# A change to a kernel

A Trainium2 kernel in raw Bass. Each change is traced through the code before it is run; then its result is given, and at the end why.

## The inputs

The reference program's inputs, by name, type and shape:

~~~text
x: float32 [4, 1024, 1024]
fside_BxSxS_0: float32 [4, 1024, 1024]
cond_512: float32 [4, 256]
L0_cond_w: float32 [1024]
L0_cond_u: float32 [1024]
L0_ffn_workspace: float32 [16, 1024]
L0_ffn_compete_w: float32 [16, 1024]
L0_ffn_compete_b: float32 [16]
L0_ffn_write_w: float32 [1024, 1024]
L0_ffn_write_b: float32 [1024]
L0_ffn_in_proj_w: float32 [3072, 1024]
L0_ffn_in_proj_b: float32 [3072]
L0_ffn_out_proj_w: float32 [1024, 1024]
L0_ffn_out_proj_b: float32 [1024]
L0_ffn_ig_w: float32 [1, 1024]
L0_ffn_ig_b: float32 [1]
L0_ffn_norm_pre_w: float32 [1024]
L0_ffn_norm_post_w: float32 [1024]
~~~

## The kernel

This version passes the check below. Parts that the changes do not touch are left out, as marked.

~~~python
import concourse.bass as bass
from concourse import mybir
from contextlib import ExitStack
fp32 = mybir.dt.float32
bf16 = mybir.dt.bfloat16
ALU = mybir.AluOpType
ACT = mybir.ActivationFunctionType
AXX = mybir.AxisListType.X
AXXY = mybir.AxisListType.XY
P = 128
B, T, C = 4, 1024, 1024
TD = 256
S, K = 16, 4
H = C // 64
NC = C // P
# ... lines 16 to 18 left out
HP = H // 2
Q = 4
TQ = T // Q
# ... lines 22 to 26 left out
def wait(eng, sem, count):
    if not (isinstance(count, int) and count <= 0):
        eng.wait_ge(sem, count)
# ... lines 30 to 40 left out
def build(nc, xT, kT, x, cond, w_cols, u_cols, work_t, cw_cols, npre_cols, npost_cols, cb_col, wr_T, wr_b, wq, wk_T,
          wv_T, bq_cols, bk_cols, bv_cols, wo_T, wo_b, npost, out):
    with ExitStack() as ctx:
        def sb(name, shape, dt=fp32):
            return ctx.enter_context(nc.sbuf_tensor(name, shape, dt))
        def sem(name):
            return ctx.enter_context(nc.semaphore(name))
# ... lines 48 to 50 left out
        xn_d = [nc.dram_tensor(f"x{t}_natural_scratch", [2 * B * T, C // 2], fp32).ap() for t in range(2)]
        rows_in = [sem(f"rows_in_{k}") for k in range(K)]
        xn_out = [[[sem(f"x{t}_natural_out_{pr}_{p}") for p in range(2)] for pr in range(2)] for t in range(2)]
        fold_ps, top_ok, idx_ok, sel_ok, e4_ok, w4_ok, xb_ok = (
            sem(v) for v in ("fold_ps", "top", "index", "sel", "e4", "w4", "Xb"))
# ... lines 56 to 78 left out
        def cut(at, n):
            return work[:, at:at + n]
# ... lines 81 to 88 left out
        weights = {"wr": (wr_T, [W0[:, 1024 * a:1024 * a + 1024] for a in range(8)]),
# ... lines 90 to 93 left out
        w_in = [[sem(f"weights_in_{i}_{a}") for a in range(8)] for i in range(3)]
        w_place = {"wr": 0, "wk": 1, "wv": 2, "wq": 0, "wo": 1}
        w_count = {"wr": (16, 48), "wk": (16, 48), "wv": (16, 32), "wq": (32, 64), "wo": (32, 64)}
        early = [(v, a) for v in ("wr", "wk", "wv") for a in range(8)]
        def send_weights(sp, v, a):
            sp.dma_start(weights[v][1][a], weights[v][0][:, a, :]).then_inc(w_in[w_place[v]][a], 16)
        def natural_stored(eng, t, m):
            if m >= 0:
                eng.wait_ge(xn_out[t][m // 16][m % 2], 16 * (m % 16 // 2 + 1))
        banks = [ctx.enter_context(nc.psum_tensor(f"bank{i}", [P, 2 * 512], fp32)) for i in range(4)]
# ... lines 104 to 107 left out
        cin = sem("const_in")
        c_id = sem("const_ident")
        c_dve = sem("const_dve")
        c_act = sem("const_act")
        hc_base, hc_dup, hc_in = (sem(f"head_const_{v}") for v in ("base", "dup", "in"))
# ... lines 113 to 123 left out
        def constants_sp(sp):
            sp.dma_start(kbuf[0], kT[0, :, :]).then_inc(k_in[0], 16)
            sp.dma_start(condb.rearrange("p (b d) -> p b d", b=B),
                         cond.rearrange("(o b) d -> o b d", o=1).broadcast_to([P, B, TD])).then_inc(cin, 16)
# ... lines 128 to 134 left out
        def constants_pool(pool):
# ... lines 136 to 141 left out
            for q in range(Q):
                nc.gpsimd.affine_select(out=fold[:], in_=fold[:], compare_op=ALU.not_equal, fill=1.0,
                                        base=-32 * q, pattern=[[0, 2], [-1, S]], channel_multiplier=1).then_inc(c_id, 1)
                pool.wait_ge(c_id, 5 + q)
        def constants_dve(dve):
# ... lines 147 to 157 left out
            step(nc.vector.tensor_reduce(small[:, 0:4], condb.rearrange("p (b d) -> p b d", b=B), AXX, ALU.add))
            step(nc.vector.tensor_tensor(cwz[:, :, 0:S], cwraw.rearrange("p (c s) -> p c s", c=NC),
                                         nprec[:].rearrange("p (c o) -> p c o", o=1).broadcast_to([P, NC, S]),
                                         ALU.mult))
            dve.wait_ge(c_act, 3)
            step(nc.vector.tensor_scalar(small[:, 8:12], small[:, 4:8], 1.0, None, ALU.add))
            step(nc.vector.reciprocal(small[:, 12:16], small[:, 8:12]))
            step(nc.vector.tensor_scalar(small[:, 16:20], small[:, 12:16], 0.5, 0.5, ALU.mult, ALU.add))
            step(nc.vector.tensor_scalar(small[:, 20:24], small[:, 12:16], 0.2, 0.8, ALU.mult, ALU.add))
            half = small[:, 16:20].rearrange("p (b o) -> p b o", o=1).broadcast_to([P, B, NC])
            g4 = small[:, 20:24].rearrange("p (b o) -> p b o", o=1).broadcast_to([P, B, NC])
            step(nc.vector.tensor_tensor(decay[:].rearrange("p (b c) -> p b c", b=B),
                                         wcol[:].rearrange("p (b c) -> p b c", b=B), half, ALU.mult))
            step(nc.vector.tensor_tensor(decay_ps.rearrange("p (b c) -> p b c", b=B),
                                         wcol[:].rearrange("p (b c) -> p b c", b=B), half, ALU.mult))
            step(nc.vector.tensor_tensor(decay2, decay[:], decay_ps, ALU.mult))
            step(nc.vector.tensor_copy(gain[:], g4))
        def head_constants_dve(dve):
            dve.wait_ge(c_id, 4)
            for q in range(B):
                nc.vector.memset(base[32 * q:32 * q + 32, 1:2], 2.0 * T * q + 0.25).then_inc(hc_base, 1)
            quarters = ident[:].rearrange("p (q r) -> p q r", q=Q)
            nc.vector.tensor_reduce(base[:, 0:1], quarters[:, :, S:32], AXXY, ALU.add).then_inc(hc_base, 1)
            dve.wait_ge(hc_base, B + 1)
            nc.vector.tensor_tensor(base[:, 0:1], base[:, 0:1], base[:, 1:2], ALU.add).then_inc(hc_dup, 1)
            for h in range(2):
                nc.vector.tensor_copy(dup[:, :, h, :], quarters[:, :, 0:S]).then_inc(hc_dup, 1)
            nc.vector.tensor_reduce(sumq[:, 0:32], ident[:].rearrange("p (q r) -> p r q", q=Q), AXX, ALU.add)\
                .then_inc(hc_base, 1)
            dve.wait_ge(hc_base, B + 2)
            nc.vector.tensor_copy(sumq[:, 32:P].rearrange("p (q r) -> p q r", q=Q - 1),
                                  sumq[:, 0:32].rearrange("p (o r) -> p o r", o=1).broadcast_to([P, Q - 1, 32]))\
                .then_inc(hc_dup, 1)
        def constants_act(act):
# ... lines 192 to 194 left out
            nc.scalar.activation(wcol[:], wcol[:], ACT.Exp, scale=-1.0).then_inc(c_act, 1)
# ... lines 196 to 198 left out
            nc.scalar.activation(small[:, 4:8], small[:, 0:4], ACT.Exp, scale=-1.0).then_inc(c_act, 1)
        HT = T // 2
        ev, od = slice(0, HT), slice(HT, T)
# ... lines 202 to 210 left out
        lgacc = cut1(17408, B * TQ).rearrange("p (b t) -> p b t", b=B)
        ps_num, ps_den, ps_nat = banks[0], banks[1], banks[2]
        ps_lg, ps_ss = banks[3][:, 0:TQ], banks[3][:, TQ:2 * TQ]
        head_sems, tail_sems = {}, {}
        def stage_sem(held, name):
            if name not in held:
                held[name] = sem(name)
            return held[name]
        def fold_logits(done):
            for q in range(Q):
                for b in (2, 3):
                    last = nc.tensor.matmul(fold_to[32 * b:32 * b + 32, q * TQ:(q + 1) * TQ], dup[:, q, :, :],
                                            lgacc[:, b, :], start=True, stop=True, skip_group_check=True)
            last.then_inc(done, 1)
        fold_to, lgfold = banks[3], cut(48640, T)
        def pair_rows(pr):
            return slice(64 * pr, 64 * pr + 64)
# ... lines 228 to 230 left out
        def top_index(dve, t, pr, logit):
# ... lines 232 to 235 left out
            for rows, to in ((slice(0, 64), slice(0, 64)),) if pr == 0 else \
                    ((slice(64, 96), slice(0, 32)), (slice(96, P), slice(32, 64))):
                nc.vector.tensor_scalar(gidx[pr][to, :], idx8[rows, 0:K], 2.0, base[rows, 0:1], ALU.mult, ALU.add)\
                    .then_inc(idx_ok, 1)
            nc.vector.tensor_scalar(top8[h, 8:12], top8[h, 0:4], cbcol[h, :], None, ALU.add).then_inc(sel_ok, 1)
# ... lines 241 to 263 left out
        def sum_rows(dve, t, pr, k):
# ... lines 265 to 270 left out
            else:
                dve.wait_ge(xb_ok, 2 * K * t + K * pr + k)
                nc.vector.scalar_tensor_tensor(Xb[h, :], rowsG[k][h, :], top8[h, 8 + k:9 + k], Xb[h, :],
                                               ALU.mult, ALU.add).then_inc(xb_ok, 1)
        x0_out = sem("x0_out")
# ... lines 276 to 279 left out
        sumk_ok, den_ok, guard_ok, l2_ok = csem("sumk_ok"), csem("den_ok"), csem("guard_ok"), csem("l2_ok")
        s_ok, y_ok, euv_used, num_ok = csem("s_ok"), csem("y_ok"), csem("euv_used"), csem("num_ok")
        x0_ok, sq_ok, nat_ok, nat_ev = csem("x0_ok"), csem("sq_ok"), csem("nat_ok"), csem("nat_ev")
        lg_ok, lg_ev = csem("lg_ok"), csem("lg_ev")
        rln_ok, rstd_ok, fold_in = csem("rln_ok"), csem("rstd_ok"), csem("fold_in")
        CH = C // 2
        XbT, t1, tsum, natk, natv, wsT = (
            [cut(24576 + at + 256 * pr, 256) for pr in range(2)] for at in (0, 512, 1024, 1536, 2304, 2816))
# ... lines 288 to 298 stand in the diff
        obias = lgT
        xTb = [cut(36864 + 1024 * p, 1024).rearrange("p (c t) -> p c t", c=NC) for p in range(2)]
        xT_in = [sem("xT_in_even"), sem("xT_in_odd")]
        xr = [cut(45184 + 1024 * p, C) for p in range(2)]
        xr_in = [sem("xr_in_even"), sem("xr_in_odd")]
        xn_tiles = [v.rearrange("(m p h) c -> m p (h c)", m=NT, h=2) for v in xn_d]
        def load_x(sp, t, b, tc, m, p):
            if t == 0:
# ... lines 307 to 314 left out
        def head(t):
            h = Parts()
            def hsem(name):
                return stage_sem(head_sems, f"head_{name}")
            c_in, st_s = hsem("constants_in"), hsem("bias_out")
            sc_ps = stage_sem(tail_sems, "tail_scores_ps")
            xbt_ps, xbt_ok, wr_ps, t1_ok, t2_ok = (hsem(x) for x in ("XbT_ps", "XbT", "write_ps", "t1", "t2"))
            ssq_ok, ln_ok, rs_ok, ws_ok, wst_ps = (hsem(x) for x in ("ssq", "ln", "rstd", "ws", "wsT_ps"))
# ... lines 323 to 329 stand in the diff
            psW = [banks[2 * pr][:, 512:768] for pr in range(2)]
            psV, psVT = psW, [banks[2 * pr][:, 768:1024] for pr in range(2)]
            psQ = [banks[2 * pr][:, 768:769] for pr in range(2)]
            psC = banks[1][:, 0:256]
            def wait_weights(eng, v, a):
                eng.wait_ge(w_in[w_place[v]][a], w_count[v][t])
            def prod(i):
                return banks[(0, 3)[i % 2]]
# ... lines 338 to 348 stand in the diff
                                 .rearrange("(o c) -> o c", o=1).broadcast_to([32, TQ])).then_inc(c_in, 16)
            def sp_program(sp):
                for a in range(8):
                    sp.wait_ge(wr_ps, 8 + a + 1)
                    send_weights(sp, "wq", a)
                for a in range(8):
                    sp.wait_ge(kk_ps, 8 + a + 1)
                    send_weights(sp, "wo", a)
                sp.wait_ge(ob_zero, 1)
                sp.dma_start(obias[0:S, :], wo_b.rearrange("(o c) -> o c", o=1).broadcast_to([S, C])).then_inc(ob_in, 16)
                sp.wait_ge(sb_ok, 1)
                for g in range(2):
                    sp.dma_start(sb_d[:, 4 * g:4 * g + 4, :].rearrange("b j s -> j b s"),
                                 brows[::32, P * g:P * g + P].rearrange("j (b s) -> j b s", b=B))\
                        .then_inc(st_s, 16)
                for pr in range(2):
                    for p in range(2):
                        sp.wait_ge(xn_out[t][pr][p], 16 * 8)
                sp.wait_ge(x0_out if t == 0 else x1T_out, 16 * NT)
                sp.wait_ge(st_s, 32)
                sp.dma_start(sbias.rearrange("p b x -> p (b x)"),
                             sb_d.rearrange("(o b) h r -> o (b h r)", o=1).broadcast_to([P, B * HS]))\
                    .then_inc(bias_in, 16)
# ... lines 372 to 377 stand in the diff
                    for q in range(Q):
                        last = nc.tensor.matmul(
                            ps[32 * q:32 * q + 32, :], xT[:, c, :], weights[name][1][c][:, TQ * q:TQ * q + TQ],
                            start=(c == 0), stop=(c == NC - 1), skip_group_check=True)
                    last.then_inc(done, 1)
            def unfold(ps, src, done):
                for j in range(2):
                    last = nc.tensor.transpose(ps[:, j * P:(j + 1) * P], src[:, j * P:(j + 1) * P], ident[:])
                last.then_inc(done, 1)
            def pe_columns(pe, pr):
                pe.wait_ge(xb_ok, 2 * K * t + K * pr + K)
                for j in range(4):
                    last = nc.tensor.transpose(psX[pr][:, j * P:(j + 1) * P], Xb[:, j * P:(j + 1) * P], ident[:])
                last.then_inc(xbt_ps, 1)
            def pe_write(pe, pr, at, to):
                if at == 0:
                    pe.wait_ge(xbt_ok, 2 * pr + 2)
                project(pe, psW[pr], XbT[pr], "wr", wr_ps, at, to)
            def pe_program(pe):
# ... lines 397 to 405 left out
                def values(pr, at, to):
                    if at == 0:
                        pe.wait_ge(ln_ok, pr + 1)
                    project(pe, psV[pr], wsT[pr], "wv", vv_ps, at, to)
# ... lines 410 to 431 left out
                for hp in range(HP):
                    r0 = 32 * (hp % 4)
                    last = nc.tensor.matmul(psC[r0:r0 + 1, hp // 4 * P:(hp // 4 + 1) * P], bqc[:, hp:hp + 1],
                                            kkz[:, hp, :, :], start=True, stop=True, skip_group_check=True)
                last.then_inc(sb_ps, 1)
                values_turned(1)
                pe.wait_ge(vv_ok, 4)
                for hp in range(HP):
                    ps = prod(hp)
                    wait_product(pe, hp - 2)
                    wait_weights(pe, "wq", hp)
                    for c in range(NC):
                        last = nc.tensor.matmul(ps[:, c * P:(c + 1) * P],
                                                weights["wq"][1][hp][:, c * P:(c + 1) * P], kkz[:, hp, :, :],
                                                start=True, stop=True)
# ... lines 447 to 469 stand in the diff
                                            start=(c == 0), stop=(c == NC - 1))
                last.then_inc(sc_ps, 1)
            def copy_product(eng, copy, i):
                eng.wait_ge(prod_ps, i + 1)
                copy(Amat[:, :, i, :].rearrange("p b (c r) -> p b c r", c=NC),
                     prod(i)[:, :].rearrange("p (c b r) -> p b c r", c=NC, b=B))\
                    .then_inc(ev_d if i % 2 else ev_a, 1)
            def pool_program(pool, used):
# ... lines 478 to 484 left out
                nc.gpsimd.memset(obias[:], 0.0).then_inc(ob_zero, 1)
            def act_columns(act, pr):
                act.wait_ge(xbt_ps, pr + 1)
                for half in range(2):
                    nc.scalar.activation(
                        XbT[pr][:, 4 * half:4 * half + 4, :].rearrange("p j (b s) -> p j b s", b=2),
                        psX[pr].rearrange("p (j b h s) -> p j b h s", j=4, b=B, h=2)[:, :, 2 * pr:2 * pr + 2, half, :],
                        ACT.Copy).then_inc(xbt_ok, 1)
            def act_program(act):
                def norm(pr):
# ... lines 495 to 498 left out
                    nc.scalar.activation(q[:, 1:2], psQ[pr], ACT.Ln, bias=tiny[:, 2:3], scale=1.0 / C)\
                        .then_inc(ln_ok, 1)
                    act.wait_ge(ln_ok, pr + 1)
                    nc.scalar.activation(q[:, 2:3], q[:, 1:2], ACT.Exp, scale=-0.5).then_inc(rs_ok, 1)
                def keys(pr):
                    act.wait_ge(kk_ps, NC * (pr + 1))
                    act.wait_ge(rs_ok, pr + 1)
                    nc.scalar.activation(natk[pr], psK[pr], ACT.Copy, scale=hstat[:, 4 * pr + 2:4 * pr + 3])\
                        .then_inc(kn_ok, 1)
                def values(pr):
                    act.wait_ge(vv_ps, NC * (pr + 1))
                    nc.scalar.activation(natv[pr], psV[pr], ACT.Copy, scale=hstat[:, 4 * pr + 2:4 * pr + 3])\
                        .then_inc(vn_ok, 1)
                top_exp(act, t, 1)
                norm(0)
# ... lines 514 to 522 stand in the diff
                values(0)
                keys(1)
# ... lines 525 to 534 stand in the diff
                dve.wait_ge(c_in, 16 * Q)
                if t == 0:
                    dve.wait_ge(hc_in, 16 * 9)
                for pr in range(2):
                    nc.vector.tensor_tensor(t1[pr], wbb, ws[:, 0 if t == 0 else pr, :], ALU.add).then_inc(t1_ok, 1)
                top_weights(dve, t, 1)
                def written(pr):
                    dve.wait_ge(wr_ps, NC * (pr + 1))
                    dve.wait_ge(t1_ok, pr + 1)
                    nc.vector.tensor_tensor(tsum[pr], psW[pr], t1[pr], ALU.add).then_inc(t2_ok, 1)
                    dve.wait_ge(wst_ps, pr + 1)
                    nc.vector.tensor_tensor(wsT[pr].rearrange("p (q j) x -> p j q x", q=Q),
                                            psN[pr].rearrange("p (j q x) -> p j q x", j=2, q=Q),
                                            npostc[:].rearrange("p (q j o) -> p j q o", q=Q, o=1)
                                            .broadcast_to([P, 2, Q, 32]), ALU.mult).then_inc(wsT_ok, 1)
                    dve.wait_ge(rs_ok, pr + 1)
                    if pr == 0:
                        dve.wait_ge(t1_ok, 2)
                    nc.vector.scalar_tensor_tensor(ws[:, pr, :], tsum[pr], hstat[:, 4 * pr + 2:4 * pr + 3], npq,
                                                   ALU.mult, ALU.mult).then_inc(ws_ok, 1)
                def spread(pr, ps, z, bias, have, done):
                    dve.wait_ge(have, pr + 1)
# ... lines 557 to 566 stand in the diff
                for k in range(K):
# ... lines 568 to 574 stand in the diff
                spread(1, psKT, kkz, bkc, kt_ps, kk_ok)
                dve.wait_ge(sb_ps, 1)
                nc.vector.tensor_copy(brows[:, 0:2 * P], psC).then_inc(sb_ok, 1)
                spread(1, psVT, vvz, bvc, vt_ps, vv_ok)
# ... lines 579 to 589 stand in the diff
            return h
        def stage1(nexth):
            with nc.Block() as block:
                @block.sync
                def _(sp):
                    def store_natural(n):
                        b, c = n // NC, n % NC
                        wait(sp, nat_ev, n + 1)
                        rows = xn_d[0].rearrange("(b u p h) c -> b h p u c", b=B, u=NC, h=2)
                        sp.dma_start(rows[b, c // 4, :, :, c % 4 * P:c % 4 * P + P],
                                     nst[n % 2].rearrange("p (u c) -> p u c", u=NC)).then_inc(xn_out[0][n // 16][n % 2], 16)
                    constants_sp(sp)
                    for n in range(NT):
# ... lines 603 to 607 left out
                        if n == 3:
                            sp.dma_start(npb, npost.rearrange("(o c) -> o c", o=1).broadcast_to([P, C])).then_inc(hc_in, 16)
                            for q in range(Q):
                                quarter, part = slice(TQ * q, TQ * q + TQ), slice(32 * q, 32 * q + 32)
# ... lines 612 to 614 left out
                        if 4 <= n < 28:
                            send_weights(sp, *early[n - 4])
                        if 20 <= n < 24:
                            q = n - 20
                            wait(sp, lg_ev, 2)
                            for b in range(2):
                                for e in range(2):
                                    to = 32 * b + S * e
                                    sp.dma_start(lgfold[to:to + S, TQ * q:TQ * q + TQ], lgacc[32 * q:32 * q + S, b, :])\
# ... lines 624 to 640 left out
                def _(act):
                    nc.scalar.preload_act_table_set("natural_log_exp_and_others")
                    constants_act(act)
                    for i in range(NT + 3):
                        if i < NT:
# ... lines 646 to 652 left out
                            nc.scalar.activation(r, r, ACT.Exp, scale=-1.0).then_inc(er_raw, 1)
                        if 0 <= i - 3 < NT:
# ... lines 655 to 657 left out
                            nc.scalar.activation(nst[n % 2], ps_nat[:, :], ACT.Copy).then_inc(nat_ev, 1)
                            if n % NC == NC - 1:
                                wait(act, lg_ok, n + 1)
                                wait(act, lg_ev, n // NC)
                                nc.scalar.activation(rstd, ps_ss, ACT.Ln, bias=tiny[:, 2:3], scale=1.0 / C)\
                                    .then_inc(rln_ok, 1)
                                wait(act, rln_ok, n // NC + 1)
                                nc.scalar.activation(rstd, rstd, ACT.Exp, scale=-0.5).then_inc(rstd_ok, 1)
                        if 0 <= i - 2 < NT:
                            n = i - 2
                            wait(act, s_ok, n + 1)
                            nc.scalar.activation(den[n % 2], den[n % 2], ACT.Exp, scale=-1.0).then_inc(y_ok, 1)
                            if n == NT - 1:
                                top_exp(act, 0, 0)
                        if i < NT:
# ... lines 673 to 679 left out
                            nc.scalar.activation(diag[i % 2], ident[:], ACT.Copy, scale=decay[:, i:i + 1])\
# ... lines 681 to 699 left out
                def _(dve):
                    constants_dve(dve)
                    def half(dst, src, d, done, x, y):
                        nc.vector.scalar_tensor_tensor(dst[:, x], src[:, y], d, src[:, x], ALU.mult, ALU.add)\
                            .then_inc(done, 1)
                    def forward(v, d2, done):
                        nc.vector.tensor_tensor_scan(v[:, od], d2, v[:, od], 0.0, ALU.mult, ALU.add).then_inc(done, 1)
                    def backward(v, d2, done):
                        back = v[:, ev][:, ::-1]
                        nc.vector.tensor_tensor_scan(back, d2, back, 0.0, ALU.mult, ALU.add).then_inc(done, 1)
# ... lines 710 to 717 left out
                    for n in range(NT + 1):
# ... lines 719 to 746 left out
                        if n > 0:
# ... lines 748 to 752 left out
                            scale = gain[:].rearrange("p b c -> p (b c)")[:, n - 1:n]
# ... lines 754 to 773 left out
                def _(pool):
# ... lines 775 to 792 left out
                    for i in range(1, NT + 2):
# ... lines 794 to 796 left out
                        if i > 1:
# ... lines 798 to 801 left out
                            nc.gpsimd.tensor_tensor(den[n % 2], den[n % 2], rbuf[n % 3], ALU.add).then_inc(s_ok, 1)
# ... lines 803 to 808 left out
                def _(pe):
                    pe.wait_ge(c_id, 8)
                    def add(ps, w, v, at, start):
                        n = v.shape[-1]
                        return nc.tensor.matmul(ps[:, at:at + n], w, v, start=start, stop=not start,
                                                skip_group_check=True)
                    for n in range(NT + 1):
                        p = n % 2
                        if n > 0:
                            g = gfv[1 - p]
                            wait(pe, gfv_ok, 2 * n)
                            add(ps_num, ident[:], g[:, ev], 0, False)
                            add(ps_num, ident[:], g[:, od], HT, False)
                            add(ps_num, diag[1 - p], g[:, HT:T - 1], 1, False)
                            add(ps_num, diag[1 - p], g[:, 1:HT], HT, False).then_inc(num_ok, 1)
                        if n < NT:
# ... lines 825 to 827 left out
                            add(ps_den, ident[:], gfk[:, ev], 0, True)
                            add(ps_den, ident[:], gfk[:, od], HT, True)
                            add(ps_den, diag[p], gfk[:, HT:T - 1], 1, False)
                            add(ps_den, diag[p], gfk[:, 1:HT], HT, False).then_inc(sumk_ok, 1)
                        if n > 0:
                            wait(pe, x0_ok, n)
                            wait(pe, nat_ev, n - 1)
                            for tc in range(NC):
                                last = nc.tensor.transpose(ps_nat[:, tc * P:(tc + 1) * P], x0T[:, tc * P:(tc + 1) * P],
                                                           ident[:])
                            last.then_inc(nat_ok, 1)
                        if n < NT:
                            wait(pe, euv_ok, n + 1)
                            wait(pe, x0_ok, n)
                            add(ps_num, ident[:], euv[p][:, ev], 0, True)
                            add(ps_num, ident[:], euv[p][:, od], HT, True).then_inc(euv_used, 1)
                        if n > 0:
# ... lines 845 to 848 left out
                            for ps, w, v in ((ps_lg, cwz[:, c, :], x0T), (ps_ss, sumsq_w[:], den[1 - p])):
                                for q in range(Q):
                                    last = nc.tensor.matmul(ps[32 * q:32 * q + 32, :], w, v[:, q * TQ:(q + 1) * TQ],
                                                            start=(c == 0 and ps is ps_lg), stop=(c == NC - 1),
                                                            skip_group_check=True)
                            last.then_inc(lg_ok, 1)
                    pe.wait_ge(lg_ev, B)
# ... lines 856 to 860 left out
        x1s = [cut(38912 + 1024 * i, 1024) for i in (0, 1)]
        y = cut(40960, C)
        sc = [cut(41984 + 256 * i, 256) for i in (0, 1)]
        att, attT = cut(42496, 256), cut(42752, 256)
        x1T, lp = cut(43008, C), cut(44032, P)
        lognat = [cut(44160 + P * i, P).rearrange("p (b h s) -> p b h s", b=B, h=2) for i in range(NC)]
        xo = [cut(43008, C), cut(44032, C)]
        junk = cut(47232, 512).bitcast(bf16)
        stat = sb("stat", [P, 8])
        mx, den16 = sb("mx", [P, H]), sb("den16", [P, H])
        def tail(t, nexth):
            first = t == 0
# ... lines 873 to 881 left out
            if first:
# ... lines 883 to 891 left out
            ps_s = [banks[0][:, 0:256], banks[0][:, 512:768]]
            ps_at, ps_l = banks[1][:, 0:256], banks[1][:, 512:640]
            ps_l2, ps_lt = banks[1][:, 640:672], banks[1][:, 768:768 + P]
            ps_o, ps_x = banks[2], banks[3]
            rcp, mxp = (den16[:], mx[:]) if first else (banks[3][:, 512:528], banks[3][:, 528:544])
# ... lines 897 to 902 left out
            def turned_to(m):
                return ps_lt if m < NT else (banks[1][:, 0:P], banks[2][:, 0:P], banks[2][:, 512:512 + P])[m - NT]
            def tiles(eng, body, lag):
                if first:
                    for n in range(NT + lag):
                        body(n, n % 2)
                else:
                    over_tiles(eng, body, lag)
            with nc.Block() as block:
                @block.sync
                def _(sp):
                    def store(m, p):
                        if first:
# ... lines 916 to 919 left out
                        elif isinstance(m, int) and m == NT - 2:
                            sp.wait_ge(last_fin, 1)
                            sp.dma_start(out[m, :, :], x1s[p]).then_inc(x1_out[p], 16)
                        elif isinstance(m, int) and m == NT - 1:
                            for h in range(2):
                                half = slice(CH * h, CH * h + CH)
# ... lines 926 to 930 left out
                    def load_residual(m, p):
                        if not (isinstance(m, int) and m < 2):
                            wait(sp, y_ok, m - 1)
                            load_rows(sp, t, m, p)
                        if not first:
                            wait(sp, fin, m - 1)
                            sp.dma_start(xo[p], x[m, :, :]).then_inc(xo_in[p], 16)
                    def step(b, tc, m, p):
                        if not (isinstance(m, int) and m < 2):
                            wait(sp, sc_ps, m - 1)
                            load_x(sp, t, b, tc, m, p)
                        if exists(m - 4):
# ... lines 943 to 949 stand in the diff
                            for tc in range(NC):
                                step(b, tc, b * NC + tc, tc % 2)
                        else:
                            with sp.Fori(0, NC // 2) as j:
                                for p in range(2):
                                    step(b, j * 2 + p, j * 2 + (b * NC + p), p)
                    if first:
                        wait(sp, sc_ps, NT)
# ... lines 958 to 972 left out
                def _(pe):
                    def scores(m, p, part):
# ... lines 975 to 978 left out
                        for c in range(4 * part, 4 * part + 4):
                            last = nc.tensor.matmul(ps_s[p], xTb[p][:, c, :], Amat[:, i, :, c * 32:c * 32 + 32],
                                                    start=(c == 0), stop=(c == NC - 1))
                        if part == 1:
                            last.then_inc(sc_ps, 1)
                    def body(m, p):
                        if exists(m + 1):
                            scores(m + 1, 1 - p, 0)
                        if exists(m):
                            wait(pe, att_ok, m + 1)
                            wait(pe, at_ev, m)
                            for k in range(2):
                                last = nc.tensor.transpose(ps_at[:, k * P:(k + 1) * P], att[:, k * P:(k + 1) * P],
                                                           ident[:])
                            last.then_inc(at_ps, 1)
                        if first and turns(m) and m < NT:
                            logits_turned(m)
                            if m == NT - 1:
                                nexth.pe_columns(pe, 0)
                        if exists(m + 1):
                            scores(m + 1, 1 - p, 1)
                        if exists(m):
# ... lines 1001 to 1006 stand in the diff
                                    for k in range(2):
                                        last = nc.tensor.matmul(ps_o[:, cols], attT[:, k * P:(k + 1) * P],
                                                                Bmat[k][:, i, cols], start=(k == 0), stop=(k == 1),
                                                                skip_group_check=True)
                                    last.then_inc(last_o, 1)
                            else:
                                for k in range(2):
                                    for h in range(2):
                                        cols = slice(512 * h, 512 * h + 512)
                                        last = nc.tensor.matmul(ps_o[:, cols], attT[:, k * P:(k + 1) * P],
                                                                Bmat[k][:, i, cols], start=(k == 0), stop=(k == 1),
                                                                skip_group_check=True)
                                last.then_inc(o_ps, 1)
                        if first and exists(m - 2):
                            logits_of(m - 2)
                        if first and exists(m - 1):
                            columns_of(m - 1, 1 - p)
                        if first and exists(m - 2):
# ... lines 1025 to 1031 left out
                    def logits_of(n):
# ... lines 1033 to 1035 left out
                        for c in range(NC):
                            q = c % Q
                            last = nc.tensor.matmul(ps_l[32 * q:32 * q + 32, :], cwz[:, c, :],
                                                    (x1T if n < NT - 1 else y)[:, c * P:(c + 1) * P],
                                                    start=(c < Q), stop=(c >= Q), skip_group_check=True)
                        last.then_inc(l_ps, 1)
                    def columns_of(n, p):
                        wait(pe, x1_ok, n + 1)
                        for c in range(NC):
                            last = nc.tensor.transpose(ps_x[:, c * P:(c + 1) * P], x1s[p][:, c * P:(c + 1) * P],
                                                       ident[:])
                        last.then_inc(xt_ps, 1)
# ... lines 1048 to 1051 left out
                    if first:
# ... lines 1053 to 1070 left out
                def _(dve):
                    def submax(m, p):
                        s3 = sc[p].rearrange("p (h s) -> p h s", h=H)
                        wait(dve, sc_ps, m + 1)
                        wait(dve, bias_in, 16 * (t + 1))
                        nc.vector.tensor_tensor(sc[p], ps_s[p], sbias[:, m // NC, :], ALU.add)\
# ... lines 1077 to 1080 left out
                        nc.vector.tensor_tensor(s3, s3,
                                                mxp.rearrange("p (h o) -> p h o", o=1).broadcast_to([P, H, S]),
                                                ALU.subtract).then_inc(sub_ok, 1)
                    def logits_natural(m, p):
                        if first and exists(m - 3):
# ... lines 1086 to 1092 left out
                    def residual(m, p):
                        if exists(m - 1):
# ... lines 1095 to 1098 left out
                            nc.vector.tensor_tensor(y, ps_o[:, :], xr[1 - p], ALU.add).then_inc(y_ok, 1)
                    def body(m, p):
                        if exists(m):
                            e3 = sc[p].rearrange("p (h s) -> p h s", h=H)
                            wait(dve, e_ok, m + 1)
                            nc.vector.tensor_reduce(den16[:], e3, AXX, ALU.add).then_inc(sum_ok, 1)
# ... lines 1105 to 1108 left out
                            nc.vector.tensor_tensor(att.rearrange("p (h s) -> p h s", h=H), e3,
                                                    rcp.rearrange("p (h o) -> p h o", o=1)
                                                    .broadcast_to([P, H, S]), ALU.mult).then_inc(att_ok, 1)
                        if first and m == NT:
# ... lines 1113 to 1118 left out
                        elif first and m == NT + 1:
                            wait(dve, xt_ps, NT)
                            nc.vector.tensor_copy(y[:, CH:C], ps_x[:, CH:C]).then_inc(xt_ev, 1)
# ... lines 1122 to 1129 left out
                        if exists(m - 1):
                            if not first and isinstance(m, int) and m == NT - 1:
# ... lines 1132 to 1137 left out
                                nc.vector.scalar_tensor_tensor(x1s[0], x1s[0], stat[:, 2:3], xo[0], ALU.mult, ALU.add)\
# ... lines 1139 to 1141 left out
                            if not first:
# ... lines 1143 to 1149 left out
                        if first and m == 25:
                            wait(dve, lt_ev, NC)
                            top_rows(dve, 1, 0, lgT)
                        if first and m == 26:
                            top_index(dve, 1, 0, lgT)
                        if first and m == 28:
                            top_weights(dve, 1, 0)
                        if first and m in (29, 30):
                            for k in (2 * m - 58, 2 * m - 57):
                                sum_rows(dve, 1, 0, k)
                    def last_rows(z):
                        wait(dve, xr_in[1], NT * 16)
                        for h in range(2):
                            half = slice(CH * h, CH * h + CH)
# ... lines 1164 to 1167 left out
                            nc.vector.tensor_tensor(y[:, half], ps_o[:, half], xr[1][:, half], ALU.add)\
# ... lines 1169 to 1177 left out
                        for h in range(2):
                            half = slice(CH * h, CH * h + CH)
                            nc.vector.scalar_tensor_tensor(z[:, half], z[:, half], stat[:, 2:3], xo[1][:, half],
                                                           ALU.mult, ALU.add).then_inc(last_fin, 1)
# ... lines 1182 to 1189 left out
                def _(act):
                    nc.scalar.preload_act_table_set("natural_log_exp_and_others")
                    def expo(m, p):
                        wait(act, sub_ok, m + 1)
                        nc.scalar.activation(sc[p], sc[p], ACT.Exp, scale=SCALE).then_inc(e_ok, 1)
                    def att_rows(m):
                        wait(act, at_ps, m + 1)
                        wait(act, o_ps, m)
                        nc.scalar.activation(attT, ps_at, ACT.Copy).then_inc(at_ev, 1)
# ... lines 1199 to 1204 left out
                    def norm(m):
# ... lines 1206 to 1208 left out
                        nc.scalar.activation(stat[:, 1:2], stat[:, 0:1], ACT.Ln, bias=tiny[:, 2:3],
                                             scale=1.0 / C).then_inc(ln_ok, 1)
                        wait(act, ln_ok, m + 1)
                        nc.scalar.activation(stat[:, 2:3], stat[:, 1:2], ACT.Exp, scale=-0.5).then_inc(rs_ok, 1)
                    def logit_parts(m):
                        wait(act, l_ps, m + 1)
                        nc.scalar.activation(lp, ps_l, ACT.Copy).then_inc(lp_ok, 1)
# ... lines 1216 to 1219 left out
                    def next_norm(m, p):
                        q = stat2[p]
                        wait(act, ssq2_ok, m + 1)
                        nc.scalar.activation(q[:, 1:2], q[:, 0:1], ACT.Ln, bias=tiny[:, 2:3],
                                             scale=1.0 / C).then_inc(ln2_ok, 1)
                        wait(act, ln2_ok, m + 1)
                        nc.scalar.activation(q[:, 2:3], q[:, 1:2], ACT.Exp, scale=-0.5).then_inc(rs2_ok, 1)
                    def columns(m):
                        wait(act, xt_ps, m + 1)
                        if m < NT - 1:
                            wait(act, l_ps, m)
                            wait(act, x1T_out, m * 16)
                            nc.scalar.activation(x1T, ps_x[:, :], ACT.Copy).then_inc(xt_ev, 1)
                        else:
                            nc.scalar.activation(y[:, 0:CH], ps_x[:, 0:CH], ACT.Copy).then_inc(xt_ev, 1)
# ... lines 1235 to 1268 left out
                    else:
                        for h in range(2):
# ... lines 1271 to 1274 left out
                            if h == 0:
                                act.wait_ge(last_sq, 1)
                                nc.scalar.activation(stat[:, 4:5], stat[:, 0:1], ACT.Identity, bias=tiny[:, 2:3],
                                                     scale=1.0 / C).then_inc(last_eps, 1)
                        act.wait_ge(last_sq, 2)
                        act.wait_ge(last_eps, 1)
                        nc.scalar.activation(stat[:, 3:4], stat[:, 1:2], ACT.Ln, bias=stat[:, 4:5],
                                             scale=1.0 / C).then_inc(ln_ok, 1)
                        wait(act, ln_ok, NT)
                        nc.scalar.activation(stat[:, 2:3], stat[:, 3:4], ACT.Exp, scale=-0.5).then_inc(rs_ok, 1)
                if first:
                    @block.gpsimd
                    def _(pool):
                        for s in head_sems.values():
                            pool.sem_clear(s)
                        nc.gpsimd.memset(cut(44160, NC * P), 0.0).then_inc(zero_ok, 1)
                        gather_rows(pool, 1, 0)
                        nexth.pool(pool, tail_sems.values())
                else:
                    @block.gpsimd
                    def _(pool):
                        def body(m, p):
# ... lines 1297 to 1300 left out
                            nc.gpsimd.tensor_tensor(x1s[p], x1s[p], xo[p], ALU.add).then_inc(fin, 1)
# ... lines 1302 to 1307 left out
def kernel(**inputs):
# ... lines 1309 to 1312 left out
    def cols(v, rep=1):
# ... lines 1314 to 1353 left out
~~~

## The check

Each version is built for the chip and then run in the instruction-level simulator with its race detector on. The run must end, and the outputs must be finite and agree with the reference within bounds. A version can fail by a data race, a semaphore race, a deadlock, NaN or inf, wrong values, a read of memory that it has not written, or a refusal by the build. The simulator fills memory that was never written with NaN and refuses most reads of bytes that still belong to an earlier tile. The race detector takes semaphore waits and drains, with what follows from them, as order. Queue order serves between TensorE's matmuls and transposes, except in the row-tile case below; on another engine it does not order a compute instruction's write after an earlier compute instruction's read, whatever the distance. It also counts as data races, when nothing orders them, two engines on one PSUM bank and 32-partition quadrant, reads included; two matmuls from different row tiles of one tiling mode into one bank and quadrant; and two Pool instructions in which different Q7 cores both read or both write the same 16 partitions, the cores being counted from each operand's start partition. A wait on an engine's compute instruction covers its earlier compute instructions. Most reads of SBUF or PSUM bytes last written under another tensor's name are refused, padding included.

## Change 1, to the kernel above

~~~diff
--- before.py
+++ after.py
@@ -288,11 +288,21 @@
         XbT, wsT = ([v.rearrange("p (c x) -> p c x", c=NC) for v in z] for z in (XbT, wsT))
         wbb = cut(24576 + 2048, 256)
         kkz = cut(40960, 1024).rearrange("p (h b s) -> p h b s", h=HP, b=B)
-        vvz = cut(44160, 1024).rearrange("p (h b s) -> p h b s", h=HP, b=B)
+        vvz = cut(44160, 512).rearrange("p (h r b s) -> p h r b s", h=HP, r=2, b=2)
         brows = cut(36864, CH)
         Amat = AM.rearrange("p (b h x) -> p b h x", b=B, h=HP)
         Bmat = [BM[:, 4096 * k:4096 * k + 4096].rearrange("p (b x) -> p b x", b=B) for k in range(2)]
-        groups = [(k, b) for b in range(B) for k in range(2)]
+        groups = [(k, r) for r in range(2) for k in range(2)]
+        Bodd = [cut(1024 * g, C) for g in range(4)]
+        brows_in = [[sem(f"B_rows_in_{r}_{e}") for e in range(2)] for r in range(2)]
+        def send_rows(sp, t, g, e):
+            k, r = groups[g]
+            sp.wait_ge(grp_odd, 4 * t + g + 1)
+            sp.wait_ge(grp_first if e else grp_second, 4 * t + g + 1)
+            for j in range(4):
+                rows = slice(32 * j + S * e, 32 * j + S * e + S)
+                sp.dma_start(Bmat[k][rows, 2 * r + 1 - e, :], Bodd[g][rows, :]).then_inc(brows_in[r][e], 16)
+        grp_odd, grp_first, grp_second = (sem(f"B_{v}") for v in ("odd", "first", "second"))
         sbias = sb("sbias", [P, B, HS])
         bias_in = sem("score_bias_in")
         x1T_out = sem("x1T_out")
@@ -323,7 +333,7 @@
             wsT_ok, kk_ps, kz, kk_ok, vv_ps, vv_ok = (hsem(x) for x in ("wsT", "kk_ps", "kkz0", "kk", "vv_ps", "vv"))
             ss_ps, kn_ok, vn_ok, kt_ps, vt_ps = (hsem(x) for x in ("ssq_ps", "kk_nat", "vv_nat", "kkT_ps", "vvT_ps"))
             prod_ps, ev_a, ev_d, sb_ps, sb_ok = (hsem(x) for x in ("prod_ps", "ev_act", "ev_dve", "sb_ps", "sb"))
-            grp_ps, grp_d, grp_a, ob_zero, ob_in = (hsem(x) for x in ("B_ps", "B_dve", "B_act", "bias_zero", "bias_in"))
+            grp_ps, ob_zero, ob_in = (hsem(x) for x in ("B_ps", "bias_zero", "bias_in"))
             psX = [banks[2 * pr][:, 0:512] for pr in range(2)]
             psN = [banks[2 * pr][:, 0:256] for pr in range(2)]
             psK, psKT = psN, [banks[2 * pr][:, 256:512] for pr in range(2)]
@@ -338,11 +348,8 @@
             def wait_product(eng, i):
                 if i >= 0:
                     eng.wait_ge(ev_d if i % 2 else ev_a, i // 2 + 1)
-            def group_bank(g):
-                return banks[1 + g % 3]
-            def wait_group(eng, g):
-                if g >= 0:
-                    eng.wait_ge(grp_a if g % 2 else grp_d, g // 2 + 1)
+            def group_bank(g, e):
+                return banks[(1, 2, 3, 0)[2 * (g % 2) + e]]
             def sp_write_bias(sp):
                 for q in range(Q):
                     sp.dma_start(wbb[32 * q:32 * q + 32, :], wr_b[TQ * q:TQ * q + TQ]
@@ -372,6 +379,8 @@
                 for m in range(2):
                     load_x(sp, t, 0, m, m, m)
                     load_rows(sp, t, m, m)
+                for g in range(2):
+                    send_rows(sp, t, g, 1)
             def project(pe, ps, xT, name, done, at, to):
                 for c in range(at, to):
                     wait_weights(pe, name, c)
@@ -447,23 +456,28 @@
                     last.then_inc(prod_ps, 1)
                 pe.wait_ge(vv_ok, 8)
                 pe.wait_ge(sb_ok, 1)
-                for g, (k, b) in enumerate(groups):
+                for g, (k, r) in enumerate(groups):
                     if g < 2:
                         for j in range(4):
                             wait_weights(pe, "wo", 4 * k + j)
-                    if g == 2:
+                    if g == 1:
+                        wait_product(pe, HP - 2)
                         wait_product(pe, HP - 1)
-                    wait_group(pe, g - 3)
+                    if g > 1:
+                        pe.wait_ge(grp_odd, 4 * t + g - 1)
+                        pe.wait_ge(grp_first, 4 * t + g - 1)
+                        pe.wait_ge(grp_second, 4 * t + g - 1)
                     for half in range(2):
                         cols = slice(CH * half, CH * half + CH)
                         for j in range(4):
-                            last = nc.tensor.matmul(group_bank(g)[32 * j:32 * j + 32, cols],
-                                                    vvz[:, 4 * k + j, b, :], weights["wo"][1][4 * k + j][:, cols],
-                                                    start=True, stop=True, skip_group_check=True)
-                    last.then_inc(grp_ps, 1)
-                wait_product(pe, HP - 2)
-                wait_product(pe, HP - 1)
+                            for e in range(2):
+                                rows = slice(64 * e, 64 * e + 64)
+                                last = nc.tensor.matmul(group_bank(g, e)[32 * j:32 * j + 32, cols],
+                                                        vvz[rows, 4 * k + j, r, :, :], weights["wo"][1][4 * k + j][rows, cols],
+                                                        start=True, stop=True, skip_group_check=True)
+                        last.then_inc(grp_ps, 1)
                 pe.wait_ge(ob_zero, 1)
+                pe.wait_ge(grp_odd, 4 * t + 4)
                 pe.wait_ge(xT_in[0], 16 + 256 * t)
                 for c in range(NC):
                     last = nc.tensor.matmul(banks[0][:, 0:HS], xTb[0][:, c, :], Amat[:, 0, :, c * 32:c * 32 + 32],
@@ -514,9 +528,7 @@
                 zeros = ident[:].rearrange("p (o i) -> p o i", o=1).broadcast_to([P, HP, P])
                 if t == 1:
                     act.wait_ge(x1T_out, 16 * NT)
-                for z in (kkz, vvz):
-                    nc.scalar.activation(z.rearrange("p h b s -> p h (b s)"), zeros, ACT.Copy, scale=0.0)\
-                        .then_inc(kz, 1)
+                nc.scalar.activation(kkz.rearrange("p h b s -> p h (b s)"), zeros, ACT.Copy, scale=0.0).then_inc(kz, 1)
                 keys(0)
                 act_columns(act, 1)
                 norm(1)
@@ -525,10 +537,15 @@
                 values(1)
                 for i in range(0, HP, 2):
                     copy_product(act, lambda o, x: nc.scalar.activation(o, x, ACT.Copy), i)
-                for g in range(1, 8, 2):
-                    k, b = groups[g]
-                    act.wait_ge(grp_ps, g + 1)
-                    nc.scalar.activation(Bmat[k][:, b, :], group_bank(g)[:, :], ACT.Copy).then_inc(grp_a, 1)
+                for g, (k, r) in enumerate(groups):
+                    act.wait_ge(grp_ps, 2 * g + 2)
+                    if k == 0:
+                        act.wait_ge(grp_first, 4 * t + g + 1)
+                        nc.scalar.activation(Bmat[k][:, 2 * r + 1, :], group_bank(g, 0)[:, :], ACT.Copy).then_inc(grp_second, 1)
+                    else:
+                        nc.scalar.activation(Bodd[g], group_bank(g, 1)[:, :], ACT.Copy).then_inc(grp_odd, 1)
+                        act.wait_ge(grp_second, 4 * t + g + 1)
+                        nc.scalar.activation(Bmat[k][:, 2 * r, :], group_bank(g, 0)[:, :], ACT.Copy).then_inc(grp_first, 1)
             def dve_program(dve, logit):
                 top_rows(dve, t, 1, logit)
                 top_index(dve, t, 1, logit)
@@ -557,10 +574,16 @@
                     for j in range(2):
                         for e in range(2):
                             rows = slice(64 * e, 64 * e + 64)
+                            have_s = ps[pr][rows, P * j:P * j + P].rearrange("p (q b s) -> p q b s", q=Q, b=2)
+                            if z is kkz:
+                                to = z[rows].rearrange("p (q j) (r b) (e s) -> p j q r (b e) s", j=2, r=2, e=2)\
+                                    [:, j, :, pr, slice(0, 4, 3) if e == 0 else slice(1, 3), :]
+                            else:
+                                to = z[rows].rearrange("p (q j) r b s -> p j q r b s", j=2)[:, j, :, pr, :, :]
+                                if e == 1:
+                                    have_s = have_s[:, :, ::-1, :]
                             nc.vector.tensor_tensor(
-                                z[rows].rearrange("p (q j) b s -> p j q b s", j=2)
-                                [:, j, :, 2 * pr:2 * pr + 2, S * e:S * e + S],
-                                ps[pr][rows, P * j:P * j + P].rearrange("p (q b s) -> p q b s", q=Q, b=2),
+                                to, have_s,
                                 bias[rows, :].rearrange("p (q j o i) -> p j q o i", j=2, o=1, i=1)[:, j, :, :, :]
                                 .broadcast_to([64, Q, 2, S]), ALU.add).then_inc(done, 1)
                 written(0)
@@ -568,7 +591,7 @@
                     if k == 0:
                         dve.wait_ge(xbt_ps, 1)
                     sum_rows(dve, t, 1, k)
-                dve.wait_ge(kz, 2)
+                dve.wait_ge(kz, 1)
                 spread(0, psKT, kkz, bkc, kt_ps, kk_ok)
                 written(1)
                 spread(0, psVT, vvz, bvc, vt_ps, vv_ok)
@@ -579,11 +602,13 @@
                 for i in range(1, HP, 2):
                     copy_product(dve, nc.vector.tensor_copy, i)
                 dve.wait_ge(ob_in, 16)
-                for g in range(0, 8, 2):
-                    k, b = groups[g]
-                    dve.wait_ge(grp_ps, g + 1)
-                    nc.vector.tensor_tensor(Bmat[k][:, b, :], group_bank(g)[:, :], obias[:], ALU.add)\
-                        .then_inc(grp_d, 1)
+                for g, (k, r) in enumerate(groups):
+                    dve.wait_ge(grp_ps, 2 * g + 2)
+                    if k == 0:
+                        nc.vector.tensor_tensor(Bmat[k][:, 2 * r, :], group_bank(g, 0)[:, :], obias[:], ALU.add).then_inc(grp_first, 1)
+                        nc.vector.tensor_tensor(Bodd[g], group_bank(g, 1)[:, :], obias[:], ALU.add).then_inc(grp_odd, 1)
+                    else:
+                        nc.vector.tensor_copy(Bmat[k][:, 2 * r + 1, :], group_bank(g, 0)[:, :]).then_inc(grp_second, 1)
             h.sp_write_bias, h.sp = sp_write_bias, sp_program
             h.pe_columns, h.pe_write, h.pe = pe_columns, pe_write, pe_program
             h.act_columns, h.act, h.dve, h.pool = act_columns, act_program, dve_program, pool_program
@@ -943,7 +968,16 @@
                             store(m - 4, p)
                         if exists(m - 2):
                             load_residual(m - 2, p)
-                        if first and 4 <= m < 28:
+                        if isinstance(m, int) and m < 3:
+                            for k in range(2):
+                                send_rows(sp, t, (0, 2, 2)[m] + k, (0, 1, 0)[m])
+                        if first and m == 8:
+                            for r in range(2):
+                                for e in range(2):
+                                    sp.wait_ge(brows_in[r][e], 8 * 16)
+                        if first and 8 <= m < 28:
+                            send_weights(sp, *early[m - 8])
+                        if first and 24 <= m < 28:
                             send_weights(sp, *early[m - 4])
                     for b in range(B):
                         if b == 0 or first:
@@ -1001,6 +1035,12 @@
                             i = m // NC
                             wait(pe, at_ev, m + 1)
                             wait(pe, y_ok, m)
+                            if isinstance(m, int) and m == 0:
+                                pe.wait_ge(brows_in[0][1], 128 * t + 128)
+                            if isinstance(m, int) and m == 3:
+                                pe.wait_ge(brows_in[0][0], 128 * t + 128)
+                                for e in range(2):
+                                    pe.wait_ge(brows_in[1][e], 128 * t + 128)
                             if not first and isinstance(m, int) and m == NT - 1:
                                 for h in range(2):
                                     cols = slice(512 * h, 512 * h + 512)
~~~

### Trace

1. The hunks in order.
- Layout: `vvz` shrinks to 512 columns as `(h r b s)`. `groups` becomes `(k, r)`, giving (0,0), (1,0), (0,1), (1,1). New are `Bodd[0..3]` at work 0 to 4096, `brows_in[r][e]`, `send_rows`, and the lasting semaphores `grp_odd`, `grp_first`, `grp_second`.
- `grp_d` and `grp_a` leave the head semaphores.
- `group_bank(g, e)` gives banks[1], banks[2] for even g and banks[3], banks[0] for odd g. `wait_group` goes.
- SP program: `send_rows` for g = 0, 1 with e = 1.
- PE group loop: 64-row matmuls for e = 0, 1, with two `grp_ps` increments per g.
- ACT: only `kkz` is zeroed; new group copies.
- DVE `spread`: new target views; `kz` wait is 1; new group copies.
- Tail SP: remaining row sends, a `brows_in` wait at m = 8, and early weights shifted. Tail PE: `brows_in` waits at m = 0 and m = 3.

2. Is `vvz` written in full without its zero fill? HP = 8, so 8·2·2·16 = 512 columns. `spread` writes `[:, j, :, pr, :, :]` for j = 0, 1, pr = 0, 1 and both 64-row halves, so every column is covered. PE waits `vv_ok` 8, which is 2 calls × 4. No zeros are needed.

3. Do the swapped slots agree? For `kkz`, `(b e)` counts four 16-wide slots. e = 0 takes 0 and 3; e = 1 takes 1 and 2. So in odd b the even head sits in slot 1 and the odd head in slot 0. In the value matmul, e = 0 gives rows 0–15 of each 32 for b = 2r and rows 16–31 for b = 2r+1, both the even head. For e = 1, `have_s[:, :, ::-1, :]` puts b = 2r+1 first. `send_rows` with e = 1 moves rows 16–31 into `Bmat[k][.., 2r, :]`, and with e = 0 rows 0–15 into 2r+1. That matches the attention columns. `obias`, filled in rows 0–15, enters through `Bmat[2r]` and `Bodd` of k = 0, once per batch. The values are consistent.

4. Row tiles: can e = 0 and e = 1 meet in one bank? e = 0 uses banks[1] or banks[3], e = 1 uses banks[2] or banks[0]. They are disjoint. The earlier full-row products in banks[0] and banks[3] are closed by `wait_product` for HP−2 and HP−1 at g = 1. A 64-row operand starting at partition 64 with its output at 32j is a tile position the Trainium skill's TensorE page describes.

5. Counts of `grp_ps`: the increment stands inside `for half`, so g ends at 2g+2. DVE and ACT wait `2 * g + 2`, that is 2, 4, 6, 8. They agree.

6. Who raises the three lasting semaphores at t = 0?
- g = 0: DVE raises `grp_first`, then `grp_odd`; ACT, after `grp_first` ≥ 1, raises `grp_second`.
- g = 1: ACT raises `grp_odd`; DVE raises `grp_second`; ACT, after `grp_second` ≥ 2, raises `grp_first`.
- g = 2 repeats g = 0, and g = 3 repeats g = 1.
Each semaphore therefore has two engines raising it in turn, and the waits name small counts. The question is whether those increments are ordered.

7. `grp_second`, first two increments. ACT at g = 0 copies banks[1] after `grp_first` ≥ 1. DVE at g = 1 waits only `dve.wait_ge(grp_ps, 2 * g + 2)`, so 4. PE reaches 4 after g = 1, whose only new waits are `wait_product(pe, HP - 2)` and `wait_product(pe, HP - 1)`. Neither depends on ACT's g = 0 copy. DVE's `tensor_copy` from banks[3] may therefore complete before ACT's copy from banks[1].

8. Who waits for `grp_second` ≥ 1? PE at g = 2: `pe.wait_ge(grp_second, 4 * t + g - 1)` is 1. It is meant to say that ACT finished reading banks[1], which g = 2 overwrites with e = 0. DVE's g = 1 increment can meet it instead. The two neighbouring waits do not help: `grp_first` ≥ 1 comes from the DVE's own read before ACT starts, and `grp_odd` ≥ 1 from DVE's banks[2] read or from ACT's g = 1. Since DVE's `grp_odd` of g = 0 can supply that count, ACT's copy is not implied. The wait is ambiguous, and behind it lies a possible PE write against an ACT read in banks[1].

9. `grp_odd`: DVE raises for `Bodd[0]`, ACT for `Bodd[1]`. ACT's g = 1 copy waits `grp_ps` 4 and follows ACT's g = 0 copy, which needed only `grp_first` ≥ 1, raised before DVE's `Bodd[0]` write. So the first `grp_odd` count may come from ACT. SP's `sp.wait_ge(grp_odd, 4 * t + g + 1)` at g = 0 could then start the DMA from an unfinished `Bodd[0]`. This is a second ambiguous wait.

10. `grp_first`: ACT at g = 1 follows `grp_first` ≥ 1, so its increment is after DVE's first. But DVE at g = 2 waits `grp_ps` 6, and PE at g = 2 asks counts of 1 only. DVE's g = 2 increment is unordered with ACT's g = 1 increment. SP's wait for 2 in `send_rows(sp, t, 1, 1)` is open to both.

11. Does ordinary timing hide this? DVE's `Bodd[0]` add lies between its `grp_first` and its `grp_second` of g = 1, and ACT's copy runs beside that add. The likely completion order is the intended one, so values may come out right. That gives the detector no order, and both engines' increments remain candidates for one wait.

12. Deadlock: ACT at g = 1 waits `grp_second` ≥ 2, raised by its own g = 0 and by DVE g = 1, which needs only `grp_ps` 4. DVE never waits for ACT in the loop. PE at g = 2 needs g = 0 work only. No cycle appears.

13. `brows_in[r][e]`: two groups × four DMAs × 16 = 128 per stage. PE waits 128t+128 at m = 0 for [0][1] and at m = 3 for the rest, and the sends go out by m = 2. Full totals make these unambiguous. Early weights: m = 8..27 sends 0..19 and m = 24..27 sends 20..23, so all 24 go out. Whether work 0–4096 is free for `Bodd` depends on left-out lines.

14. Weighing: the layout, counts, bank split and row sends hold. The fault is that `grp_second`, `grp_odd` and `grp_first` are shared by ACT and DVE without an order between neighbouring increments, while PE and SP wait for the intermediate counts. The ambiguity is present on every schedule; the bank or buffer conflict behind it occurs only on some. A semaphore race is the expected first report, with a data race on banks[1] or `Bodd[0]` second.

Verdict before the run: it fails with a semaphore race (chance of passing: 9 in 100).

### Result

The version failed with a semaphore race.

~~~text
SemaphoreRace: SP (I-450) waits for semaphore $190 B_odd >= 1, which can be met by DVE (I-2322) (incremented it to 1) and also by Activation (I-1264) (incremented it to 2): on hardware the wait may pass after either.
~~~

## Trying a fix

Step 9 found it: SP I-450 is the `grp_odd` wait of group 0, DVE I-2322 the `Bodd[0]` add, Activation I-1264 the `Bodd[1]` copy. Steps 7 to 10 show the sharing throughout; one counter per raising engine supplies order and adds no semaphores.

~~~diff
--- before.py
+++ after.py
@@ -298,10 +298,15 @@
         def send_rows(sp, t, g, e):
             k, r = groups[g]
-            sp.wait_ge(grp_odd, 4 * t + g + 1)
-            sp.wait_ge(grp_first if e else grp_second, 4 * t + g + 1)
+            wait_part(sp, t, g, "odd")
+            wait_part(sp, t, g, "first" if e else "second")
             for j in range(4):
                 rows = slice(32 * j + S * e, 32 * j + S * e + S)
                 sp.dma_start(Bmat[k][rows, 2 * r + 1 - e, :], Bodd[g][rows, :]).then_inc(brows_in[r][e], 16)
-        grp_odd, grp_first, grp_second = (sem(f"B_{v}") for v in ("odd", "first", "second"))
+        grp_d, grp_a = sem("B_dve"), sem("B_act")
+        group_parts = {"first": ((grp_d, 1), (grp_a, 3)), "odd": ((grp_d, 2), (grp_a, 2)),
+                       "second": ((grp_a, 1), (grp_d, 3))}
+        def wait_part(eng, t, g, v):
+            held, at = group_parts[v][g % 2]
+            eng.wait_ge(held, 6 * t + 3 * (g // 2) + at)
         sbias = sb("sbias", [P, B, HS])
         bias_in = sem("score_bias_in")
@@ -465,7 +470,6 @@
                         wait_product(pe, HP - 1)
                     if g > 1:
-                        pe.wait_ge(grp_odd, 4 * t + g - 1)
-                        pe.wait_ge(grp_first, 4 * t + g - 1)
-                        pe.wait_ge(grp_second, 4 * t + g - 1)
+                        for v in group_parts:
+                            wait_part(pe, t, g - 2, v)
                     for half in range(2):
                         cols = slice(CH * half, CH * half + CH)
@@ -478,5 +482,5 @@
                         last.then_inc(grp_ps, 1)
                 pe.wait_ge(ob_zero, 1)
-                pe.wait_ge(grp_odd, 4 * t + 4)
+                wait_part(pe, t, 3, "odd")
                 pe.wait_ge(xT_in[0], 16 + 256 * t)
                 for c in range(NC):
@@ -541,10 +545,10 @@
                     act.wait_ge(grp_ps, 2 * g + 2)
                     if k == 0:
-                        act.wait_ge(grp_first, 4 * t + g + 1)
-                        nc.scalar.activation(Bmat[k][:, 2 * r + 1, :], group_bank(g, 0)[:, :], ACT.Copy).then_inc(grp_second, 1)
+                        wait_part(act, t, g, "first")
+                        nc.scalar.activation(Bmat[k][:, 2 * r + 1, :], group_bank(g, 0)[:, :], ACT.Copy).then_inc(grp_a, 1)
                     else:
-                        nc.scalar.activation(Bodd[g], group_bank(g, 1)[:, :], ACT.Copy).then_inc(grp_odd, 1)
-                        act.wait_ge(grp_second, 4 * t + g + 1)
-                        nc.scalar.activation(Bmat[k][:, 2 * r, :], group_bank(g, 0)[:, :], ACT.Copy).then_inc(grp_first, 1)
+                        nc.scalar.activation(Bodd[g], group_bank(g, 1)[:, :], ACT.Copy).then_inc(grp_a, 1)
+                        wait_part(act, t, g, "second")
+                        nc.scalar.activation(Bmat[k][:, 2 * r, :], group_bank(g, 0)[:, :], ACT.Copy).then_inc(grp_a, 1)
             def dve_program(dve, logit):
                 top_rows(dve, t, 1, logit)
@@ -606,8 +610,8 @@
                     dve.wait_ge(grp_ps, 2 * g + 2)
                     if k == 0:
-                        nc.vector.tensor_tensor(Bmat[k][:, 2 * r, :], group_bank(g, 0)[:, :], obias[:], ALU.add).then_inc(grp_first, 1)
-                        nc.vector.tensor_tensor(Bodd[g], group_bank(g, 1)[:, :], obias[:], ALU.add).then_inc(grp_odd, 1)
+                        nc.vector.tensor_tensor(Bmat[k][:, 2 * r, :], group_bank(g, 0)[:, :], obias[:], ALU.add).then_inc(grp_d, 1)
+                        nc.vector.tensor_tensor(Bodd[g], group_bank(g, 1)[:, :], obias[:], ALU.add).then_inc(grp_d, 1)
                     else:
-                        nc.vector.tensor_copy(Bmat[k][:, 2 * r + 1, :], group_bank(g, 0)[:, :]).then_inc(grp_second, 1)
+                        nc.vector.tensor_copy(Bmat[k][:, 2 * r + 1, :], group_bank(g, 0)[:, :]).then_inc(grp_d, 1)
             h.sp_write_bias, h.sp = sp_write_bias, sp_program
             h.pe_columns, h.pe_write, h.pe = pe_columns, pe_write, pe_program
~~~

Each counter now has one raising engine, so a count names one copy and the copies before it. DVE and ACT each raise six counts per stage, which `6 * t + 3 * (g // 2)` follows, and no wait cycle appears. One semaphore fewer is held. The remaining risk is a second fault that the first hid, likely in the reuse of work columns 0 to 4096 by `Bodd`, which rests on left-out lines. Chance of passing: 80 in 100.

The patched version passed the check.

The run confirms that one counter per raising engine satisfies the check; the patched version was not run on a chip. The patch cures the fault on all three shared semaphores. It gives up no overlap that the change set out to gain: PE's `grp_d` waits for 1 and then 2 repeat one engine's order. The second fault whose risk the forecast placed at work columns 0 to 4096 did not appear. No hunk was tested alone.

## Why change 1 failed

The check decides: unordered increments of two engines must not be able to meet one wait in each other's place. An uncounted increment is safe when it is ordered after the wait or after the counted increments, and here it was neither. Before the change DVE alone raised `grp_d` and ACT alone `grp_a`.

The Trainium skill's overview says engines run in parallel, synchronized only through semaphores. A chip could thus start the row DMA from an unfinished `Bodd[0]`. That order was not run and needs DVE to lag.

The trace in hindsight. Step 9 decided it, and the conclusions of steps 7, 8 and 10 hold for the other shared counts. Step 7's list of PE's waits at g = 1 is incomplete: it omits `wait_weights(pe, "wo", 4 * k + j)`, which does not depend on ACT's g = 0 copy either.

Step 13 left open, because of left-out lines, whether work 0 to 4096 is free for `Bodd`; the patched version keeps that placement, so the check accepts it. Its pass likewise accepts the slot layout, the bank split and the row sends. Step 11's likely completion order is a guess, though it agrees with the printed 1 and 2.

The conflict behind step 8, PE overwriting banks[1] before ACT has read it, is closed in the patched version: at t = 0, g = 2 PE waits `grp_a` ≥ 1, whose first count is ACT's copy from banks[1].

To carry over. When a change lets two engines alternate in raising one semaphore, check for every wait below the final total whether the other engine's later increment can arrive first. Look especially where that engine's only wait on the first one is met before the work being counted.
